# A change to a kernel

A Trainium2 kernel in raw Bass. Each change is traced through the code before it is run; then its result is given, and at the end why.

## The inputs

The reference program's inputs, by name, type and shape:

~~~text
x: float32 [4, 256, 256]
ctx_512: float32 [4, 256, 64]
L0_attn_Wq: float32 [256, 256]
L0_attn_Wk: float32 [256, 256]
L0_attn_Wv: float32 [256, 256]
L0_attn_Wo: float32 [256, 256]
L0_attn_rms_w: float32 [256]
L0_xattn_W_k: float32 [64, 64]
L0_xattn_b_k: float32 [64]
L0_xattn_ln_gamma: float32 [256]
L0_xattn_ln_beta: float32 [256]
L0_ffn_Wr: float32 [256, 8]
L0_ffn_We: float32 [8, 256, 256]
L0_ffn_be: float32 [8, 256]
~~~

## The kernel

This version passes the check below. Parts that the changes do not touch are left out, as marked.

~~~python
from contextlib import ExitStack
import numpy as np
import concourse.bass as bass
from concourse import mybir
F32 = mybir.dt.float32
F32R = mybir.dt.float32r
U32 = mybir.dt.uint32
ALU = mybir.AluOpType
ACT = mybir.ActivationFunctionType
AX_X = mybir.AxisListType.X
P = 128
B, T, D = 4, 256, 256
TILES = T // P
KC = D // P
H, DH = 16, 16
GROUPS = H * DH // P
PAIRS = 4
QUADS = H // 4
ROT = DH // 4
DC = 64
E, TOP = 8, 2
UNITS = TILES * E // 2
EARLY = 6
LN_EPS, RMS_EPS, SIM_EPS = 1e-5, 1e-5, 1e-6
SIM_SCALE = T ** -0.5
FRONT_STEPS, BACK_STEPS = 2, 14
C_IDENT = 0
C_COS = C_IDENT + P
C_SIN = C_COS + TILES * ROT
C_KDEC = C_SIN + TILES * 2 * ROT
C_QDEC = C_KDEC + H
C_PAR = C_QDEC + GROUPS * P
C_BLOCK = C_PAR + 4
C_IOTA = C_BLOCK + P
C_ALL = C_IOTA + E
# ... lines 36 to 59 left out
class Count:
    def __init__(self, each):
        self.each, self.n, self.i = each, 0, 0
    def begin(self, i):
        self.i, self.n = i, 0
    def tick(self):
        self.n += 1
        return 1
    def now(self):
        return self.i * self.each + self.n
def decoder_layer(nc, x, ctx, wq, wk, wv, wo, rms_w, w_k, b_k, ln_gamma, ln_beta, wr, we, be,
                  consts, decay, out):
    with ExitStack() as stack:
        def sb(name, shape, dt=F32):
            return stack.enter_context(nc.sbuf_tensor(name, shape, dt))
        def sem(name):
            return stack.enter_context(nc.semaphore(name))
# ... lines 77 to 80 left out
        w_o = sb("w_o", [P, KC, D])
        rms_col = sb("rms_col", [P, KC])
        w_ctx = sb("w_ctx", [DC, DC])
        w_ctxT = sb("w_ctxT", [DC, DC])
        b_ctx = sb("b_ctx", [DC, 1])
        gam = sb("gam", [P, T])
        bet = sb("bet", [P, T])
        w_r = sb("w_r", [P, KC, E])
        w_r_s = sb("w_r_hi_lo", [P, KC, 2, E], F32R)
        w_e = sb("w_e", [P, KC, E * D])
        w_e_s = [sb(f"w_e_{n}", [P, KC, E * D], F32R) for n in ("hi", "lo")]
        b_e = sb("b_e", [E, D])
        nhalf = sb("nhalf", [P, 2])
        act_warm = sb("act_warm", [P, 2])
        onescol = sb("onescol", [P, 1])
        ident = cst[:, C_IDENT:C_IDENT + P]
        xin = sb("xin", [P, TILES, D])
        xres = sb("xres", [P, TILES, D])
        cin = sb("cin", [P, TILES, DC])
        ctxT = sb("ctxT", [DC, T])
        kvT = sb("kvT", [DC, T])
        kv = sb("kv", [P, TILES, DC])
        stats = [sb(f"stats{n}", [P, TILES, 6]) for n in range(4)]
        mv = [sb(f"mv{n}", [P, TILES, 2]) for n in range(4)]
# ... lines 105 to 121 left out
        rms_rs = sb("rms_rs", [P, TILES])
        x1 = sb("x1", [P, TILES, D])
        pT = sb("pT", [P, KC, T])
        pkvT = sb("pkvT", [DC, T])
        sim_b = sb("sim_b", [P, TILES])
        z = sb("z", [P, TILES, T])
        zg = sb("zg", [P, TILES, T])
# ... lines 129 to 144 left out
        gw = sb("gw", [P, TOP, TILES])
        gpart = sb("gpart", [P, TOP, TILES, E])
        gate = sb("gate", [P, TILES, E])
        gateT = sb("gateT", [E, T])
        biases = sb("biases", [P, TILES, D])
        acc = sb("acc", [P, TILES, D])
        outb = sb("outb", [P, TILES, D])
        bank = [stack.enter_context(nc.psum_tensor(f"bank{n}", [P, 512], F32)) for n in range(6)]
        ebank = [stack.enter_context(nc.psum_tensor(f"ebank{n}", [P, 512], F32)) for n in range(2)]
        def is_last(b):
            return isinstance(b, int) and b == B - 1
        def expert_bank(b, u):
            if isinstance(b, int) and b == B - 2 and u >= EARLY:
                return bank[5 if u == 6 else 0]
            return bank[u] if 2 <= u < (EARLY if is_last(b) else 4) else ebank[(u + 1) % 2]
        s_x, s_ctx = sem("x_loaded"), sem("ctx_loaded")
        s_cst, s_dec, s_wo, s_wx, s_gb, s_wr, s_be = (
            sem(f"{n}_loaded") for n in ("consts", "decay", "wo", "wctx", "gamma_beta", "wr", "be"))
        s_wqkv = [sem(f"{n}_loaded") for n in ("wq", "wk", "wv")]
        s_we = [sem(f"we{k}_loaded") for k in range(KC)]
        s_const = sem("pool_consts_ready")
        s_hi, s_lo = sem("weights_high_parts"), sem("weights_low_parts")
        s_wqkv_hi, s_wqkv_lo = sem("wqkv_high_parts"), sem("wqkv_low_parts")
        v_front, v_back = sem("vector_front_step"), sem("vector_back_step")
        s_wo_scaled = sem("wo_scaled")
        s_wctxT_ps, s_wctxT = sem("wctxT_in_psum"), sem("wctxT_ready")
# ... lines 171 to 174 left out
        s_nT = [sem(f"ln{n}_T_on_sbuf") for n in (1, 2, 3)]
# ... lines 176 to 185 left out
        s_c_ps, s_c = sem("context_step_in_psum"), sem("context_step_on_sbuf")
        s_pk_ps, s_pk = sem("pkv_in_psum"), sem("pkv_on_sbuf")
        s_sim = sem("similarity_in_psum")
        s_sv, s_sr, s_sb = sem("sim_variance"), sem("sim_rstd"), sem("sim_shift")
        s_z, s_nm, s_ez, s_x2 = (sem("sim_normalized"), sem("sim_negmax"), sem("sim_exp"), sem("x2_ready"))
        s_lg, s_lg_read, s_gd, s_ge, s_gate = sem("logits"), sem("logits_read"), sem("gate_difference"), sem("gate_exp"), sem("gates_ready")
        s_gT_ps, s_gT, s_gb_ps, s_gb_sb, s_acc = (sem("gatesT_in_psum"), sem("gatesT_on_sbuf"),
                                         sem("expert_bias_in_psum"), sem("expert_bias_on_sbuf"), sem("biases_added"))
        s_ex, s_exd = sem("expert_pair_in_psum"), sem("expert_products_added")
        s_st0, s_st1 = sem("tile0_stored"), sem("tile1_stored")
        block = stack.enter_context(nc.Block())
        def passes(eng, body):
            body(0, True, False, False)
            body(1, True, True, False)
            with eng.Fori(2, B) as i:
                body(i, True, True, True)
            body(B, False, True, True)
            body(B + 1, False, False, True)
        @block.sync
        def _(sp):
            def load_x(i):
                sp.dma_start(xin[:], x[i].rearrange("(t p) d -> p t d", p=P)).then_inc(s_x, 16)
            load_x(0)
            for n, w in enumerate((wq, wk, wv)):
                sp.dma_start(w_qkv[:, :, n * D:(n + 1) * D], w.rearrange("(c p) n -> p c n", p=P)).then_inc(s_wqkv[n], 16)
            sp.dma_start(dec[:], decay.rearrange("p (h n) -> p h n", h=H)).then_inc(s_dec, 16)
            sp.dma_start(w_o[:], wo.rearrange("(c p) n -> p c n", p=P)).then_inc(s_wo, 16)
            for c in range(KC):
                sp.dma_start(rms_col[:, c:c + 1], rms_w[c * P:(c + 1) * P].rearrange("(p a) -> p a", a=1)).then_inc(s_wo, 16)
            for c in range(KC):
                sp.dma_start(w_e[:, c].rearrange("p (e f) -> p e f", e=E),
                             we.rearrange("e (c p) f -> p c e f", p=P)[:, c]).then_inc(s_we[c], 16)
            sp.dma_start(gam[:], ln_gamma.partition_broadcast(P)).then_inc(s_gb, 16)
            sp.dma_start(bet[:], ln_beta.partition_broadcast(P)).then_inc(s_gb, 16)
            sp.dma_start(w_r[:], wr.rearrange("(c p) e -> p c e", p=P)).then_inc(s_wr, 16)
            sp.dma_start(b_e[:], be).then_inc(s_be, 16)
            def body(i, front, back, rest):
                if front and back:
                    sp.wait_ge(s_norm[0], TILES * i)
                    sp.wait_ge(s_xres, i)
                    load_x(i)
                    sp.wait_ge(s_c_ps, 3 * (i - 1) + 1)
                    sp.dma_start(cin[:], ctx[i].rearrange("(t p) d -> p t d", p=P)).then_inc(s_ctx, 16)
                for t, done in ((0, s_st0), (1, s_st1)):
                    if rest:
                        b = i - 2
                        sp.wait_ge(s_exd, TILES * E * (b + 1) - 1 + t)
                        sp.dma_start(out[b].rearrange("(t p) d -> p t d", p=P)[:, t, :], outb[:, t, :]).then_inc(done, 16)
            passes(sp, body)
            sp.wait_ge(s_st0, 16 * B)
            sp.wait_ge(s_st1, 16 * B)
        @block.gpsimd
        def _(pool):
            nc.gpsimd.memset(nhalf[:], -0.5).then_inc(s_const, 1)
            nc.gpsimd.memset(onescol[:], 1.0).then_inc(s_const, 1)
            nc.gpsimd.memset(vpad[:], 0.0).then_inc(s_const, 1)
            pool.wait_ge(s_const, 3)
            def rsqrt(dst, src, i, ready, done, each=1):
                pool.wait_ge(ready, each * (i + 1))
                nc.gpsimd.tensor_tensor(dst[:], src[:], nhalf[:], ALU.pow).then_inc(done, 1)
            def body(i, front, back, rest):
                if back:
                    rsqrt(rs[1], ve[1], i - 1, s_var[1], s_rstd[1])
                if front:
                    rsqrt(rs[0], ve[0], i, s_var[0], s_rstd[0])
                if back:
                    rsqrt(rs[3], ve[3], i - 1, s_sv, s_sr)
                for t in range(TILES if front else 0):
                    pool.wait_ge(s_qk, TILES * i + t + 1)
                    v = qk[:, t, :].rearrange("p (h a r) -> p h a r", a=2, r=DH // 2)
                    for a in range(2):
                        at = C_SIN + (t * 2 + a) * ROT
                        sin = cst[:, at:at + ROT].unsqueeze(1).to_broadcast([P, 2 * H, ROT])
                        nc.gpsimd.tensor_tensor(rot_b[:, t, :, a, :], v[:, :, 1 - a, 0:ROT], sin,
                                                ALU.mult).then_inc(s_rb, 1)
                if front:
                    pool.wait_ge(s_rot, TILES * i + 1)
                    kdec = cst[:, C_KDEC:C_KDEC + H].unsqueeze(2).to_broadcast([P, H, DH])
                    nc.gpsimd.tensor_tensor(kd[:].rearrange("p (h d) -> p h d", h=H),
                                            qk[:, 0, D:].rearrange("p (h d) -> p h d", h=H), kdec,
                                            ALU.mult).then_inc(s_kd, 1)
                if back:
                    rsqrt(rs[2], ve[2], i - 1, s_var[2], s_rstd[2])
                if front and not back:
                    for c in range(KC):
                        pool.wait_ge(s_hi, 1 + c + 1)
                        nc.gpsimd.tensor_tensor(w_e_s[1][:, c], w_e[:, c], w_e_s[0][:, c].bitcast(F32),
                                                ALU.subtract).then_inc(s_lo, 1)
                if front:
                    rsqrt(rms_rs, rms_ve, i, s_rms_var, s_rms_rstd, TILES)
            passes(pool, body)
        @block.scalar
        def _(act):
            act.dma_start(cst[:], consts).then_inc(s_cst, 16)
            act.dma_start(cin[:], ctx[0].rearrange("(t p) d -> p t d", p=P)).then_inc(s_ctx, 16)
            act.dma_start(w_ctx[:], w_k).then_inc(s_wx, 16)
            act.dma_start(b_ctx[:], b_k.rearrange("(p a) -> p a", a=1)).then_inc(s_wx, 16)
            act.wait_ge(s_const, 1)
            act.activation(act_warm[:], nhalf[:], ACT.Exp)
            act.wait_ge(s_cst, 16)
            act.wait_ge(s_wx, 32)
            act.wait_ge(s_const, 3)
            def body(i, front, back, rest):
                j = i - 1
                ln3_banks = ebank if front else bank[2:4]
                pkv_banks = bank[2:4] if front else bank[0:2]
                def transposed(n, b, banks, dst):
                    for t in range(TILES):
                        act.wait_ge(s_nT_ps[n], TILES * b + t + 1)
                        act.copy(dst[:, :, t * P:(t + 1) * P],
                                 banks[t][:, 0:D].rearrange("p (c n) -> p c n", c=KC)).then_inc(s_nT[n], 1)
                def values_queries_keys(t):
                    act.wait_ge(s_qkv_ps, TILES * i + t + 1)
                    act.copy(qk[:, t, :], bank[t][:]).then_inc(s_qk, 1)
                    vp = vpad[:, t].rearrange("p (k a) n -> p k (a n)", a=2)
                    for a in range(2):
                        o = nc.scalar.copy(vp[:, :, a * 48:a * 48 + DH],
                                           bank[2 + t][:, 0:D].rearrange("p (k a n) -> p k a n", a=2, n=DH)[:, :, a, :])
                    o.then_inc(s_v, 1)
                def softmax_exp(t):
                    act.wait_ge(s_nm, TILES * j + t + 1)
                    act.activation(ez[:, t], zb[:, t], ACT.Exp, bias=nmax[:, t:t + 1],
                                   accum_out=esum[:, t:t + 1]).then_inc(s_ez, 1)
                def head_queries(t):
                    act.wait_ge(s_qkT_ps, TILES * i + t + 1)
                    act.copy(kT[:, t], bank[t][:, D:].rearrange("p (g n) -> p g n", g=GROUPS))
                    for k in range(4):
                        o = act.activation(qx[:, t, :, k, :], bank[t][:, 0:D].rearrange("p (g n) -> p g n", g=GROUPS),
                                           ACT.Copy, scale=cst[:, C_PAR + k:C_PAR + k + 1])
                    o.then_inc(s_qkT, 1)
                def attention_out(t):
                    act.wait_ge(s_at_ps, TILES * i + t + 1)
                    src = bank[t][:, 0:D].rearrange("p (g n) -> p g n", g=GROUPS)
                    act.activation(sqT[:, t], src, ACT.Square)
                    act.copy(attT[:, t], src).then_inc(s_at, 1)
                if back:
                    transposed(1, j, bank[4:6], pT)
                def high_weights(n):
                    act.wait_ge(s_wqkv[n], 16)
                    act.copy(w_qkv_s[0][:, :, n * D:(n + 1) * D], w_qkv[:, :, n * D:(n + 1) * D]).then_inc(s_wqkv_hi, 1)
                if front and not back:
                    high_weights(0)
                if front:
                    transposed(0, i, bank[0:2], h1T[0])
                if front and not back:
                    high_weights(1)
                    high_weights(2)
                    act.wait_ge(s_wctxT_ps, 1)
                    act.copy(w_ctxT[:], bank[4][0:DC, 0:DC]).then_inc(s_wctxT, 1)
                if back:
                    for t in range(TILES):
                        act.wait_ge(s_pk_ps, TILES * j + t + 1)
                        act.activation(pkvT[:, t * P:(t + 1) * P], pkv_banks[t][0:DC, 0:P], ACT.Copy,
                                       scale=SIM_SCALE).then_inc(s_pk, 1)
                if front:
                    act.wait_ge(s_c_ps, 3 * i + 1)
                    act.copy(ctxT[:], bank[5][0:DC, 0:T]).then_inc(s_c, 1)
                    act.wait_ge(s_x, 16 * (i + 1))
                    if back:
                        act.wait_ge(s_x1, TILES * i)
                    act.copy(xres[:], xin[:]).then_inc(s_xres, 1)
                if back:
                    act.wait_ge(s_sb, i)
                    for t in range(TILES):
                        act.activation(z[:, t], bank[4][:, t * T:(t + 1) * T], ACT.Identity, bias=sim_b[:, t:t + 1],
                                       scale=rs[3][:, t:t + 1]).then_inc(s_z, 1)
                if front:
                    values_queries_keys(0)
                    act.wait_ge(s_c_ps, 3 * i + 2)
                    act.activation(kvT[:], bank[5][0:DC, 0:T], ACT.Identity, bias=b_ctx[:]).then_inc(s_c, 1)
                for t in range(TILES if back else 0):
                    softmax_exp(t)
                if front:
                    values_queries_keys(1)
                    head_queries(0)
                    act.wait_ge(s_c_ps, 3 * i + 3)
                    act.copy(kv[:], bank[5][:, 0:TILES * DC].rearrange("p (t d) -> p t d", t=TILES)).then_inc(s_c, 1)
                    head_queries(1)
                if front and not back:
                    act.wait_ge(s_wr, 16)
                    act.copy(w_r_s[:, :, 0, :], w_r[:]).then_inc(s_hi, 1)
                    for c in range(KC):
                        act.wait_ge(s_we[c], 16)
                        act.copy(w_e_s[0][:, c], w_e[:, c]).then_inc(s_hi, 1)
                if back:
                    transposed(2, j, ln3_banks, h3T[0])
# ... lines 372 to 377 left out
                    attention_out(1)
                if back:
                    act.wait_ge(s_gT_ps, i)
                    act.copy(gateT[:], bank[0][0:E, 0:T]).then_inc(s_gT, 1)
                    act.wait_ge(s_gb_ps, i)
                    if rest:
                        act.wait_ge(s_acc, i - 1)
                    act.copy(biases[:], bank[1][:].rearrange("p (t n) -> p t n", t=TILES)).then_inc(s_gb_sb, 1)
            passes(act, body)
        @block.vector
        def _(dve):
            vf, vb = Count(FRONT_STEPS), Count(BACK_STEPS)
            def ln_stats(n, src, ready):
                for t in range(TILES):
                    nc.vector.bn_stats(stats[n][:, t, :], src(t))
                dve.drain()
                for t in range(TILES):
                    nc.vector.bn_aggr(mv[n][:, t, :], stats[n][:, t, :])
                dve.drain()
                nc.vector.tensor_scalar(ve[n][:], mv[n][:, :, 1], SIM_EPS if n == 3 else LN_EPS, None,
                                        ALU.add).then_inc(ready, 1)
            def ln_apply(n, src, b):
                dve.wait_ge(s_rstd[n], b + 1)
                for t in range(TILES):
                    nc.vector.tensor_scalar(norm[n][:, t, :], src[:, t, :], mv[n][:, t, 0:1], rs[n][:, t:t + 1],
                                            ALU.subtract, ALU.mult).then_inc(s_norm[n], 1)
            def low_parts(n, b, banks, dst):
                for t in range(TILES):
                    dve.wait_ge(s_nT[n], TILES * b + t + 1)
                    cols = slice(t * P, (t + 1) * P)
                    nc.vector.tensor_tensor(dst[1][:, :, cols], banks[t][:, 0:D].rearrange("p (c n) -> p c n", c=KC),
                                            dst[0][:, :, cols].bitcast(F32), ALU.subtract).then_inc(s_nT_lo[n], 1)
            def add_expert(b, t, e, n):
# ... lines 411 to 415 left out
                if last and not (isinstance(b, int) and b == 0):
                    dve.wait_ge(s_st0 if t == 0 else s_st1, 16 * b)
                if n:
                    dve.wait_ge(s_exd, TILES * E * b + n)
                nc.vector.scalar_tensor_tensor(
                    out=outb[:, t, :] if last else acc[:, t, :], in0=expert_bank(b, u)[:, (e % 2) * D:(e % 2 + 1) * D],
                    scalar=gate[:, t, e:e + 1], in1=x2[:, t, :] if e == 0 else acc[:, t, :], op0=ALU.mult,
                    op1=ALU.add).then_inc(s_exd, 1)
            def add_unit(b, u):
                q, t = divmod(u, TILES)
                add_expert(b, t, 2 * q, 2 * u if u > 1 else 0)
                add_expert(b, t, 2 * q + 1, 2 * u + 1)
            def add_biases(b, n):
                dve.wait_ge(s_gb_sb, b + 1)
                dve.wait_ge(s_exd, TILES * E * b + n)
                nc.vector.tensor_tensor(acc[:], acc[:], biases[:], ALU.add).then_inc(s_acc, 1)
                dve.wait_ge(s_acc, b + 1)
            def body(i, front, back, rest):
                j = i - 1
                ln3_banks = ebank if front else bank[2:4]
                pkv_banks = bank[2:4] if front else bank[0:2]
                vf.begin(i)
                vb.begin(j)
                def rotate(t):
                    dve.wait_ge(s_qk, TILES * i + t + 1)
                    rows = qk[:, t, :].rearrange("p (h r) -> p h r", r=DH // 2)[:, :, 0:ROT]
                    cos = cst[:, C_COS + t * ROT:C_COS + (t + 1) * ROT].unsqueeze(1).to_broadcast([P, 4 * H, ROT])
                    ra = rot_a[:, t].rearrange("p h a r -> p (h a) r")
                    rb = rot_b[:, t].rearrange("p h a r -> p (h a) r")
                    nc.vector.tensor_tensor(ra, rows, cos, ALU.mult).then_inc(v_front, vf.tick())
                    dve.wait_ge(v_front, vf.now())
                    dve.wait_ge(s_rb, 2 * (TILES * i + t + 1))
                    nc.vector.tensor_tensor(rows, ra, rb, ALU.add).then_inc(s_rot, 1)
                def softmax_input(t):
                    dve.wait_ge(s_z, TILES * j + t + 1)
                    nc.vector.tensor_tensor(zg[:, t], z[:, t], gam[:], ALU.mult)
                    dve.drain()
                    nc.vector.tensor_tensor_reduce(out=zb[:, t], in0=zg[:, t], in1=bet[:], scale=1.0,
                                                   scalar=-3.0e38, op0=ALU.add, op1=ALU.max,
                                                   accum_out=zmax[:, t:t + 1]).then_inc(v_back, vb.tick())
                    dve.wait_ge(v_back, vb.now())
                    nc.vector.tensor_scalar(nmax[:, t:t + 1], zmax[:, t:t + 1], -1.0, None,
                                            ALU.mult).then_inc(s_nm, 1)
                def residual2(t):
                    dve.wait_ge(s_ez, TILES * j + t + 1)
                    nc.vector.reciprocal(rsum[:, t:t + 1], esum[:, t:t + 1]).then_inc(v_back, vb.tick())
                    dve.wait_ge(v_back, vb.now())
                    nc.vector.scalar_tensor_tensor(out=x2[:, t, :], in0=ez[:, t], scalar=rsum[:, t:t + 1],
                                                   in1=x1[:, t, :], op0=ALU.mult, op1=ALU.add).then_inc(s_x2, 1)
                def decay_scores(t):
                    for n in range(QUADS):
                        dve.wait_ge(s_sc_ps, QUADS * (TILES * i + t) + n + 1)
                        nc.vector.tensor_tensor(probs[:, t, 4 * n:4 * n + 4, :],
                                                bank[2 + n][:].rearrange("p (h n) -> p h n", h=4),
                                                dec[:, 4 * n:4 * n + 4, :], ALU.mult).then_inc(s_sc, 1)
                def route():
# ... lines 472 to 482 left out
                    nc.vector.tensor_copy(idxf[:], idx[:, :, 0:TOP]).then_inc(v_back, vb.tick())
                    dve.wait_ge(v_back, vb.now())
                    iota = cst[:, C_IOTA:C_IOTA + E].unsqueeze(1).to_broadcast([P, TILES, E])
                    for k in range(TOP):
                        nc.vector.tensor_tensor(onehot[:, k], iota, idxf[:, :, k:k + 1].to_broadcast([P, TILES, E]),
                                                ALU.is_equal)
                    dve.wait_ge(s_ge, i)
                    nc.vector.tensor_scalar(gden[:], gexp[:], 1.0, None, ALU.add).then_inc(v_back, vb.tick())
                    dve.wait_ge(v_back, vb.now())
                    nc.vector.reciprocal(gw[:, 0, :], gden[:]).then_inc(v_back, vb.tick())
                    dve.wait_ge(v_back, vb.now())
                    nc.vector.tensor_tensor(gw[:, 1, :], gexp[:], gw[:, 0, :], ALU.mult).then_inc(v_back, vb.tick())
                    dve.wait_ge(v_back, vb.now())
                    for k in range(TOP):
                        nc.vector.tensor_tensor(gpart[:, k], onehot[:, k],
                                                gw[:, k, :].unsqueeze(2).to_broadcast([P, TILES, E]),
                                                ALU.mult).then_inc(v_back, vb.tick())
                    dve.wait_ge(v_back, vb.now())
                    nc.vector.tensor_tensor(gate[:], gpart[:, 0], gpart[:, 1], ALU.add).then_inc(s_gate, 1)
                def late(steady=(), last=()):
                    for u in (steady if front else last) if rest else ():
                        add_unit(i - 2, u)
                        if u == (3 if front else 2):
                            add_biases(i - 2, 2 * (u + 1))
# ... lines 507 to 529 left out
                if front and not back:
                    for n in range(3):
                        dve.wait_ge(s_wqkv_hi, n + 1)
                        nc.vector.tensor_tensor(w_qkv_s[1][:, :, n * D:(n + 1) * D], w_qkv[:, :, n * D:(n + 1) * D],
                                                w_qkv_s[0][:, :, n * D:(n + 1) * D].bitcast(F32),
                                                ALU.subtract).then_inc(s_wqkv_lo, 1)
                    dve.wait_ge(s_cst, 16)
                if back:
                    dve.wait_ge(s_sim, i)
                    ln_stats(3, lambda t: bank[4][:, t * T:(t + 1) * T], s_sv)
                late(steady=(5,), last=(3,))
                if back:
                    dve.wait_ge(s_sr, i)
# ... lines 543 to 577 left out
                                            cst[:, C_BLOCK:C_BLOCK + P].unsqueeze(1).to_broadcast([P, GROUPS, P]),
                                            ALU.mult).then_inc(s_st, 1)
                if front and not back:
                    dve.wait_ge(s_hi, 1)
                    nc.vector.tensor_tensor(w_r_s[:, :, 1, :], w_r[:], w_r_s[:, :, 0, :].bitcast(F32), ALU.subtract).then_inc(s_lo, 1)
                if front:
                    decay_scores(1)
# ... lines 585 to 608 left out
        def _(pe):
            pe.wait_ge(s_cst, 16)
            def split_product(dst, a, b, a_cols, b_cols):
                parts = [(0, 0), (1, 0), (0, 1)]
                for n, (ka, kb) in enumerate(parts):
                    for c in range(KC):
                        mm = pe.matmul(dst, a[ka][:, c, a_cols], b[kb][:, c, b_cols],
                                       start=(n == 0 and c == 0), stop=(n == 2 and c == KC - 1))
                return mm
            def keep_clock(n, dst):
                for _ in range(n):
                    pe.matmul(dst[:], ident, cst[:, 0:512], start=True, stop=True)
            def transposes(n, b, banks):
                for t in range(TILES):
                    pe.wait_ge(s_norm[n], TILES * b + t + 1)
                    for c in range(KC):
                        mm = pe.transpose(banks[t][:, c * P:(c + 1) * P], norm[n][:, t, c * P:(c + 1) * P], ident)
                    mm.then_inc(s_nT_ps[n], 1)
            def body(i, front, back, rest):
                j = i - 1
                ln3_banks = ebank if front else bank[2:4]
                pkv_banks = bank[2:4] if front else bank[0:2]
                first = isinstance(i, int) and i == 0
                def expert_unit(b, u):
                    q, t = divmod(u, TILES)
                    if is_last(b):
                        if u < 2:
                            pe.wait_ge(s_exd, 2 * (UNITS * (b - 1) + u + 5))
                        elif u == 2:
                            pe.wait_ge(s_lg_read, b + 1)
                        elif u >= EARLY:
                            pe.wait_ge(s_exd, 2 * UNITS * b + 3 + t)
                    elif u == 1:
                        pe.wait_ge(s_lg_read, b + 1)
                    elif u in (2, 3):
                        pe.wait_ge(s_x1, TILES * (b + 1) + t + 1)
                    elif isinstance(b, int) and b == B - 2 and u >= EARLY:
                        pass
                    elif u >= 4:
                        pe.wait_ge(s_exd, 2 * (UNITS * b + (u - 4 if u < 6 else u - 2) + 1))
                    split_product(expert_bank(b, u)[:], h3T, w_e_s, slice(t * P, (t + 1) * P),
                                  slice(2 * q * D, 2 * (q + 1) * D)).then_inc(s_ex, 1)
                def qkv(t):
                    pe.wait_ge(s_nT_lo[0], TILES * i + t + 1)
                    cols = slice(t * P, (t + 1) * P)
                    split_product(bank[t][:], h1T, w_qkv_s, cols, slice(0, 2 * D))
                    if first and t == 0:
                        pe.wait_ge(s_wqkv_lo, 3)
                    if t == 0:
                        pe.wait_ge(s_c, 3 * i + 1)
                    split_product(bank[2 + t][:, 0:D], h1T, w_qkv_s, cols, slice(2 * D, 3 * D)).then_inc(s_qkv_ps, 1)
                def scores(t):
                    pe.wait_ge(s_qkT, TILES * i + t + 1)
                    for g in range(GROUPS):
                        for half in range(2):
                            n = 2 * g + half
                            if t > 0:
                                pe.wait_ge(s_sc, QUADS * (TILES * i + t - 1) + n + 1)
                            rows = slice(64 * half, 64 * half + 64)
                            pe.matmul(bank[2 + n][:], kT[rows, t, g, :], qx[rows, t, g, :, :],
                                      start=True, stop=True).then_inc(s_sc_ps, 1)
                def state_product():
                    pe.wait_ge(s_kd, i + 1)
                    for g in range(GROUPS):
                        vg = vpad[:, 0].rearrange("p (k a) n -> p k (a n)", a=2)[:, g * PAIRS:(g + 1) * PAIRS]
                        vg = vg.rearrange("p k (u n) -> p k u n", n=DH)[:, :, 0:4:3, :]
                        mm = pe.matmul(bank[0][:, g * P:(g + 1) * P], kd[:, g * P:(g + 1) * P], vg,
                                       start=True, stop=True)
                    mm.then_inc(s_st_ps, 1)
                def attend(t):
                    if t == 0:
# ... lines 680 to 696 left out
                def project(t):
                    pe.wait_ge(s_at, TILES * i + t + 1)
                    for g in range(GROUPS):
                        mm = pe.matmul(bank[4 + t][:, 0:1], sqT[:, t, g, :], onescol[:],
                                       start=(g == 0), stop=(g == GROUPS - 1))
                    mm.then_inc(s_ss, 1)
                    for g in range(GROUPS):
                        mm = pe.matmul(bank[2 + t][:, 0:D], attT[:, t, g, :], w_o[:, g, :],
                                       start=(g == 0), stop=(g == GROUPS - 1))
                    mm.then_inc(s_y, 1)
                def late(steady=(), last=()):
                    for u in (steady if front else last) if rest else ():
                        if back or u >= EARLY:
                            expert_unit(i - 2, u)
# ... lines 711 to 720 left out
                    transposes(0, i, bank[0:2])
                if back:
                    if rest and front:
                        pe.wait_ge(s_exd, 2 * (UNITS * (i - 2) + 4))
                    pe.wait_ge(s_c, 3 * i)
                    for t in range(TILES):
                        pe.wait_ge(s_nT[1], TILES * j + t + 1)
                        for c in range(TILES):
                            mm = pe.matmul(pkv_banks[t][0:DC, 0:P], kv[:, c, :], pT[:, c, t * P:(t + 1) * P],
                                           start=(c == 0), stop=(c == TILES - 1))
                        mm.then_inc(s_pk_ps, 1)
                late(last=(3,))
                if front:
                    for t in range(TILES):
                        mm = pe.transpose(bank[5][0:DC, t * P:(t + 1) * P], cin[:, t, :], ident)
                    mm.then_inc(s_c_ps, 1)
                if first:
                    pe.wait_ge(s_wx, 32)
                    pe.transpose(bank[4][0:DC, 0:DC], w_ctx[:], ident[0:DC, 0:DC]).then_inc(s_wctxT_ps, 1)
                if back:
                    for t in range(TILES):
                        pe.wait_ge(s_pk, TILES * j + t + 1)
                        mm = pe.matmul(bank[4][:, t * T:(t + 1) * T], pkvT[:, t * P:(t + 1) * P], kvT[:], start=True, stop=True)
                    mm.then_inc(s_sim, 1)
                if first:
                    keep_clock(2, ebank[0])
                late(steady=(6,), last=(4, 5, 6, 7))
                if back and not front:
                    keep_clock(6, bank[1])
                if front:
                    if first:
                        pe.wait_ge(s_wqkv_lo, 2)
                    qkv(0)
                    if first:
                        pe.wait_ge(s_wctxT, 1)
                    pe.matmul(bank[5][0:DC, 0:T], w_ctxT[:], ctxT[:], start=True, stop=True).then_inc(s_c_ps, 1)
                    qkv(1)
                    for t in range(TILES):
                        if t == 0:
                            pe.wait_ge(s_c, 3 * i + 2)
                        pe.wait_ge(s_rot, TILES * i + t + 1)
                        for b in range(2 * GROUPS):
                            mm = pe.transpose(bank[t][:, b * P:(b + 1) * P], qk[:, t, b * P:(b + 1) * P], ident)
                        mm.then_inc(s_qkT_ps, 1)
                        if t == 0:
                            for c in range(TILES):
                                mm = pe.transpose(bank[5][:, c * DC:(c + 1) * DC], kvT[:, c * P:(c + 1) * P], ident[0:DC, 0:DC])
                            mm.then_inc(s_c_ps, 1)
                            late(steady=(7,))
                            if not rest:
                                keep_clock(2, ebank[0])
                if front:
                    pe.wait_ge(s_c, 3 * i + 3)
                    scores(0)
                if back:
                    if front and rest:
                        pe.wait_ge(s_exd, 2 * UNITS * j)
                    transposes(2, j, ln3_banks)
                    if not front:
                        keep_clock(1, bank[1])
                if front:
                    state_product()
                if front:
                    scores(1)
                if back:
                    pe.wait_ge(s_lo, 1 + KC)
                    for t in range(TILES):
                        pe.wait_ge(s_nT_lo[2], TILES * j + t + 1)
                        for n in range(2):
                            for c in range(KC):
                                w = w_r_s[:, c] if n == 0 else w_r_s[:, c, 0]
                                dst = ln3_banks[0][:, t * 2 * E:(t * 2 + 2 - n) * E]
                                mm = pe.matmul(dst, h3T[n][:, c, t * P:(t + 1) * P], w,
                                               start=(n == 0 and c == 0), stop=(n == 1 and c == KC - 1))
                    mm.then_inc(s_lg, 1)
                if front:
                    attend(0)
# ... lines 798 to 801 left out
                    expert_unit(j, 0)
                    expert_unit(j, 1)
                if back:
                    pe.wait_ge(s_be, 16)
                    if not front:
                        pe.wait_ge(s_exd, 2 * UNITS * j)
                    pe.wait_ge(s_gate, i)
                    for t in range(TILES):
                        mm = pe.transpose(bank[0][0:E, t * P:(t + 1) * P], gate[:, t, :], ident)
                    mm.then_inc(s_gT_ps, 1)
                if front:
                    project(1)
                elif back:
                    expert_unit(j, 2)
                if back:
                    pe.wait_ge(s_gT, i)
                    for t in range(TILES):
                        mm = pe.matmul(bank[1][:, t * D:(t + 1) * D], gateT[:, t * P:(t + 1) * P], b_e[:],
                                       start=True, stop=True)
                    mm.then_inc(s_gb_ps, 1)
                if back and not front:
                    for u in range(3, EARLY):
                        expert_unit(j, u)
            passes(pe, body)
_INS = ["x", "ctx_512", "L0_attn_Wq", "L0_attn_Wk", "L0_attn_Wv", "L0_attn_Wo", "L0_attn_rms_w",
        "L0_xattn_W_k", "L0_xattn_b_k", "L0_xattn_ln_gamma", "L0_xattn_ln_beta",
        "L0_ffn_Wr", "L0_ffn_We", "L0_ffn_be"]
def kernel(**inputs):
# ... lines 830 to 835 left out
    for name, value in named:
        a = np.ascontiguousarray(value)
        arrays[f"in_{name}"] = a
        args.append(nc.dram_tensor(f"in_{name}", a.shape, mybir.dt.from_np(a.dtype), kind="ExternalInput").ap())
    args.append(nc.dram_tensor("out_0", (B, T, D), F32, kind="ExternalOutput").ap())
# ... lines 841 to 844 left out
~~~

## The check

Each version is built for the chip and then run in the instruction-level simulator with its race detector on. The run must end, and the outputs must be finite and agree with the reference within bounds. A version can fail by a data race, a semaphore race, a deadlock, NaN or inf, wrong values, a read of memory that it has not written, or a refusal by the build. The simulator fills memory that was never written with NaN and refuses most reads of bytes that still belong to an earlier tile.

## Change 1, to the kernel above

~~~diff
--- before.py
+++ after.py
@@ -23,7 +23,7 @@
 EARLY = 6
 LN_EPS, RMS_EPS, SIM_EPS = 1e-5, 1e-5, 1e-6
 SIM_SCALE = T ** -0.5
-FRONT_STEPS, BACK_STEPS = 2, 14
+FRONT_STEPS, BACK_STEPS = 2, 16
 C_IDENT = 0
 C_COS = C_IDENT + P
 C_SIN = C_COS + TILES * ROT
@@ -81,15 +81,16 @@
         w_o = sb("w_o", [P, KC, D])
         rms_col = sb("rms_col", [P, KC])
         w_ctx = sb("w_ctx", [DC, DC])
-        w_ctxT = sb("w_ctxT", [DC, DC])
-        b_ctx = sb("b_ctx", [DC, 1])
+        w_ctxT = sb("w_ctxT", [DC, TILES * DC])
+        b_ctx = sb("b_ctx", [TILES * DC, 1])
         gam = sb("gam", [P, T])
         bet = sb("bet", [P, T])
         w_r = sb("w_r", [P, KC, E])
         w_r_s = sb("w_r_hi_lo", [P, KC, 2, E], F32R)
         w_e = sb("w_e", [P, KC, E * D])
         w_e_s = [sb(f"w_e_{n}", [P, KC, E * D], F32R) for n in ("hi", "lo")]
-        b_e = sb("b_e", [E, D])
+        b_e = sb("b_e", [P, D])
+        b_e_s = sb("b_e_parts", [P, D], F32R)
         nhalf = sb("nhalf", [P, 2])
         act_warm = sb("act_warm", [P, 2])
         onescol = sb("onescol", [P, 1])
@@ -98,7 +99,7 @@
         xres = sb("xres", [P, TILES, D])
         cin = sb("cin", [P, TILES, DC])
         ctxT = sb("ctxT", [DC, T])
-        kvT = sb("kvT", [DC, T])
+        kvT = sb("kvT", [TILES * DC, T])
         kv = sb("kv", [P, TILES, DC])
         stats = [sb(f"stats{n}", [P, TILES, 6]) for n in range(4)]
         mv = [sb(f"mv{n}", [P, TILES, 2]) for n in range(4)]
@@ -122,7 +123,7 @@
         rms_rs = sb("rms_rs", [P, TILES])
         x1 = sb("x1", [P, TILES, D])
         pT = sb("pT", [P, KC, T])
-        pkvT = sb("pkvT", [DC, T])
+        pkvT = sb("pkvT", [TILES * DC, P])
         sim_b = sb("sim_b", [P, TILES])
         z = sb("z", [P, TILES, T])
         zg = sb("zg", [P, TILES, T])
@@ -145,7 +146,8 @@
         gw = sb("gw", [P, TOP, TILES])
         gpart = sb("gpart", [P, TOP, TILES, E])
         gate = sb("gate", [P, TILES, E])
-        gateT = sb("gateT", [E, T])
+        gate_s = sb("gate_parts", [P, TILES, P], F32R)
+        gateT = sb("gateT", [P, T], F32R)
         biases = sb("biases", [P, TILES, D])
         acc = sb("acc", [P, TILES, D])
         outb = sb("outb", [P, TILES, D])
@@ -164,6 +166,7 @@
         s_we = [sem(f"we{k}_loaded") for k in range(KC)]
         s_const = sem("pool_consts_ready")
         s_hi, s_lo = sem("weights_high_parts"), sem("weights_low_parts")
+        s_be_hi, s_be_lo = sem("biases_high_parts"), sem("biases_low_part")
         s_wqkv_hi, s_wqkv_lo = sem("wqkv_high_parts"), sem("wqkv_low_parts")
         v_front, v_back = sem("vector_front_step"), sem("vector_back_step")
         s_wo_scaled = sem("wo_scaled")
@@ -188,6 +191,7 @@
         s_sim = sem("similarity_in_psum")
         s_sv, s_sr, s_sb = sem("sim_variance"), sem("sim_rstd"), sem("sim_shift")
         s_z, s_nm, s_ez, s_x2 = (sem("sim_normalized"), sem("sim_negmax"), sem("sim_exp"), sem("x2_ready"))
+        s_gate_s = sem("gate_parts_ready")
         s_lg, s_lg_read, s_gd, s_ge, s_gate = sem("logits"), sem("logits_read"), sem("gate_difference"), sem("gate_exp"), sem("gates_ready")
         s_gT_ps, s_gT, s_gb_ps, s_gb_sb, s_acc = (sem("gatesT_in_psum"), sem("gatesT_on_sbuf"),
                                          sem("expert_bias_in_psum"), sem("expert_bias_on_sbuf"), sem("biases_added"))
@@ -218,7 +222,9 @@
             sp.dma_start(gam[:], ln_gamma.partition_broadcast(P)).then_inc(s_gb, 16)
             sp.dma_start(bet[:], ln_beta.partition_broadcast(P)).then_inc(s_gb, 16)
             sp.dma_start(w_r[:], wr.rearrange("(c p) e -> p c e", p=P)).then_inc(s_wr, 16)
-            sp.dma_start(b_e[:], be).then_inc(s_be, 16)
+            sp.wait_ge(s_const, 5)
+            for k in range(3):
+                sp.dma_start(b_e[32 * k:32 * k + E], be).then_inc(s_be, 16)
             def body(i, front, back, rest):
                 if front and back:
                     sp.wait_ge(s_norm[0], TILES * i)
@@ -239,7 +245,9 @@
             nc.gpsimd.memset(nhalf[:], -0.5).then_inc(s_const, 1)
             nc.gpsimd.memset(onescol[:], 1.0).then_inc(s_const, 1)
             nc.gpsimd.memset(vpad[:], 0.0).then_inc(s_const, 1)
-            pool.wait_ge(s_const, 3)
+            nc.gpsimd.memset(b_e[:], 0.0).then_inc(s_const, 1)
+            nc.gpsimd.memset(gate_s[:].bitcast(F32), 0.0).then_inc(s_const, 1)
+            pool.wait_ge(s_const, 5)
             def rsqrt(dst, src, i, ready, done, each=1):
                 pool.wait_ge(ready, each * (i + 1))
                 nc.gpsimd.tensor_tensor(dst[:], src[:], nhalf[:], ALU.pow).then_inc(done, 1)
@@ -279,16 +287,17 @@
             act.dma_start(cst[:], consts).then_inc(s_cst, 16)
             act.dma_start(cin[:], ctx[0].rearrange("(t p) d -> p t d", p=P)).then_inc(s_ctx, 16)
             act.dma_start(w_ctx[:], w_k).then_inc(s_wx, 16)
-            act.dma_start(b_ctx[:], b_k.rearrange("(p a) -> p a", a=1)).then_inc(s_wx, 16)
+            for t in range(TILES):
+                act.dma_start(b_ctx[t * DC:(t + 1) * DC], b_k.rearrange("(p a) -> p a", a=1)).then_inc(s_wx, 16)
             act.wait_ge(s_const, 1)
             act.activation(act_warm[:], nhalf[:], ACT.Exp)
             act.wait_ge(s_cst, 16)
-            act.wait_ge(s_wx, 32)
-            act.wait_ge(s_const, 3)
+            act.wait_ge(s_wx, 48)
+            act.wait_ge(s_const, 5)
             def body(i, front, back, rest):
                 j = i - 1
                 ln3_banks = ebank if front else bank[2:4]
-                pkv_banks = bank[2:4] if front else bank[0:2]
+                pkv_bank = bank[2] if front else bank[0]
                 def transposed(n, b, banks, dst):
                     for t in range(TILES):
                         act.wait_ge(s_nT_ps[n], TILES * b + t + 1)
@@ -331,12 +340,11 @@
                     high_weights(1)
                     high_weights(2)
                     act.wait_ge(s_wctxT_ps, 1)
-                    act.copy(w_ctxT[:], bank[4][0:DC, 0:DC]).then_inc(s_wctxT, 1)
-                if back:
-                    for t in range(TILES):
-                        act.wait_ge(s_pk_ps, TILES * j + t + 1)
-                        act.activation(pkvT[:, t * P:(t + 1) * P], pkv_banks[t][0:DC, 0:P], ACT.Copy,
-                                       scale=SIM_SCALE).then_inc(s_pk, 1)
+                    for t in range(TILES):
+                        act.copy(w_ctxT[:, t * DC:(t + 1) * DC], bank[4][0:DC, 0:DC]).then_inc(s_wctxT, 1)
+                if back:
+                    act.wait_ge(s_pk_ps, i)
+                    act.activation(pkvT[:], pkv_bank[:, 0:P], ACT.Copy, scale=SIM_SCALE).then_inc(s_pk, 1)
                 if front:
                     act.wait_ge(s_c_ps, 3 * i + 1)
                     act.copy(ctxT[:], bank[5][0:DC, 0:T]).then_inc(s_c, 1)
@@ -352,7 +360,7 @@
                 if front:
                     values_queries_keys(0)
                     act.wait_ge(s_c_ps, 3 * i + 2)
-                    act.activation(kvT[:], bank[5][0:DC, 0:T], ACT.Identity, bias=b_ctx[:]).then_inc(s_c, 1)
+                    act.activation(kvT[:], bank[5][:, 0:T], ACT.Identity, bias=b_ctx[:]).then_inc(s_c, 1)
                 for t in range(TILES if back else 0):
                     softmax_exp(t)
                 if front:
@@ -362,6 +370,8 @@
                     act.copy(kv[:], bank[5][:, 0:TILES * DC].rearrange("p (t d) -> p t d", t=TILES)).then_inc(s_c, 1)
                     head_queries(1)
                 if front and not back:
+                    act.wait_ge(s_be, 48)
+                    act.copy(b_e_s[:], b_e[:]).then_inc(s_be_hi, 1)
                     act.wait_ge(s_wr, 16)
                     act.copy(w_r_s[:, :, 0, :], w_r[:]).then_inc(s_hi, 1)
                     for c in range(KC):
@@ -378,7 +388,7 @@
                     attention_out(1)
                 if back:
                     act.wait_ge(s_gT_ps, i)
-                    act.copy(gateT[:], bank[0][0:E, 0:T]).then_inc(s_gT, 1)
+                    act.copy(gateT[:], bank[0][:, 0:T]).then_inc(s_gT, 1)
                     act.wait_ge(s_gb_ps, i)
                     if rest:
                         act.wait_ge(s_acc, i - 1)
@@ -433,7 +443,7 @@
             def body(i, front, back, rest):
                 j = i - 1
                 ln3_banks = ebank if front else bank[2:4]
-                pkv_banks = bank[2:4] if front else bank[0:2]
+                pkv_bank = bank[2] if front else bank[0]
                 vf.begin(i)
                 vb.begin(j)
                 def rotate(t):
@@ -499,6 +509,12 @@
                                                 ALU.mult).then_inc(v_back, vb.tick())
                     dve.wait_ge(v_back, vb.now())
                     nc.vector.tensor_tensor(gate[:], gpart[:, 0], gpart[:, 1], ALU.add).then_inc(s_gate, 1)
+                    dve.wait_ge(s_gate, i)
+                    nc.vector.tensor_copy(gate_s[:, :, 0:E], gate[:]).then_inc(v_back, vb.tick())
+                    nc.vector.tensor_copy(gate_s[:, :, 64:64 + E], gate[:]).then_inc(v_back, vb.tick())
+                    dve.wait_ge(v_back, vb.now())
+                    nc.vector.tensor_tensor(gate_s[:, :, 32:32 + E], gate[:], gate_s[:, :, 0:E].bitcast(F32),
+                                            ALU.subtract).then_inc(s_gate_s, 1)
                 def late(steady=(), last=()):
                     for u in (steady if front else last) if rest else ():
                         add_unit(i - 2, u)
@@ -578,6 +594,8 @@
                                             cst[:, C_BLOCK:C_BLOCK + P].unsqueeze(1).to_broadcast([P, GROUPS, P]),
                                             ALU.mult).then_inc(s_st, 1)
                 if front and not back:
+                    dve.wait_ge(s_be_hi, 1)
+                    nc.vector.tensor_tensor(b_e_s[64:96], b_e[64:96], b_e_s[64:96].bitcast(F32), ALU.subtract).then_inc(s_be_lo, 1)
                     dve.wait_ge(s_hi, 1)
                     nc.vector.tensor_tensor(w_r_s[:, :, 1, :], w_r[:], w_r_s[:, :, 0, :].bitcast(F32), ALU.subtract).then_inc(s_lo, 1)
                 if front:
@@ -627,7 +645,7 @@
             def body(i, front, back, rest):
                 j = i - 1
                 ln3_banks = ebank if front else bank[2:4]
-                pkv_banks = bank[2:4] if front else bank[0:2]
+                pkv_bank = bank[2] if front else bank[0]
                 first = isinstance(i, int) and i == 0
                 def expert_unit(b, u):
                     q, t = divmod(u, TILES)
@@ -721,26 +739,27 @@
                     transposes(0, i, bank[0:2])
                 if back:
                     if rest and front:
-                        pe.wait_ge(s_exd, 2 * (UNITS * (i - 2) + 4))
+                        pe.wait_ge(s_exd, 2 * (UNITS * (i - 2) + 3))
                     pe.wait_ge(s_c, 3 * i)
-                    for t in range(TILES):
-                        pe.wait_ge(s_nT[1], TILES * j + t + 1)
-                        for c in range(TILES):
-                            mm = pe.matmul(pkv_banks[t][0:DC, 0:P], kv[:, c, :], pT[:, c, t * P:(t + 1) * P],
+                    pe.wait_ge(s_nT[1], TILES * i)
+                    for c in range(TILES):
+                        for t in range(TILES):
+                            mm = pe.matmul(pkv_bank[t * DC:(t + 1) * DC, 0:P], kv[:, c, :], pT[:, c, t * P:(t + 1) * P],
                                            start=(c == 0), stop=(c == TILES - 1))
-                        mm.then_inc(s_pk_ps, 1)
+                    mm.then_inc(s_pk_ps, 1)
                 late(last=(3,))
                 if front:
                     for t in range(TILES):
                         mm = pe.transpose(bank[5][0:DC, t * P:(t + 1) * P], cin[:, t, :], ident)
                     mm.then_inc(s_c_ps, 1)
                 if first:
-                    pe.wait_ge(s_wx, 32)
+                    pe.wait_ge(s_wx, 48)
                     pe.transpose(bank[4][0:DC, 0:DC], w_ctx[:], ident[0:DC, 0:DC]).then_inc(s_wctxT_ps, 1)
                 if back:
-                    for t in range(TILES):
-                        pe.wait_ge(s_pk, TILES * j + t + 1)
-                        mm = pe.matmul(bank[4][:, t * T:(t + 1) * T], pkvT[:, t * P:(t + 1) * P], kvT[:], start=True, stop=True)
+                    pe.wait_ge(s_pk, i)
+                    for t in range(TILES):
+                        half = slice(t * DC, (t + 1) * DC)
+                        mm = pe.matmul(bank[4][:, t * T:(t + 1) * T], pkvT[half, :], kvT[half, :], start=True, stop=True)
                     mm.then_inc(s_sim, 1)
                 if first:
                     keep_clock(2, ebank[0])
@@ -752,8 +771,8 @@
                         pe.wait_ge(s_wqkv_lo, 2)
                     qkv(0)
                     if first:
-                        pe.wait_ge(s_wctxT, 1)
-                    pe.matmul(bank[5][0:DC, 0:T], w_ctxT[:], ctxT[:], start=True, stop=True).then_inc(s_c_ps, 1)
+                        pe.wait_ge(s_wctxT, TILES)
+                    pe.matmul(bank[5][:, 0:T], w_ctxT[:], ctxT[:], start=True, stop=True).then_inc(s_c_ps, 1)
                     qkv(1)
                     for t in range(TILES):
                         if t == 0:
@@ -764,7 +783,7 @@
                         mm.then_inc(s_qkT_ps, 1)
                         if t == 0:
                             for c in range(TILES):
-                                mm = pe.transpose(bank[5][:, c * DC:(c + 1) * DC], kvT[:, c * P:(c + 1) * P], ident[0:DC, 0:DC])
+                                mm = pe.transpose(bank[5][:, c * DC:(c + 1) * DC], kvT[0:DC, c * P:(c + 1) * P], ident[0:DC, 0:DC])
                             mm.then_inc(s_c_ps, 1)
                             late(steady=(7,))
                             if not rest:
@@ -802,12 +821,12 @@
                     expert_unit(j, 0)
                     expert_unit(j, 1)
                 if back:
-                    pe.wait_ge(s_be, 16)
+                    pe.wait_ge(s_be_lo, 1)
                     if not front:
                         pe.wait_ge(s_exd, 2 * UNITS * j)
-                    pe.wait_ge(s_gate, i)
-                    for t in range(TILES):
-                        mm = pe.transpose(bank[0][0:E, t * P:(t + 1) * P], gate[:, t, :], ident)
+                    pe.wait_ge(s_gate_s, i)
+                    for t in range(TILES):
+                        mm = pe.transpose(bank[0][:, t * P:(t + 1) * P], gate_s[:, t, :].bitcast(F32), ident)
                     mm.then_inc(s_gT_ps, 1)
                 if front:
                     project(1)
@@ -816,7 +835,7 @@
                 if back:
                     pe.wait_ge(s_gT, i)
                     for t in range(TILES):
-                        mm = pe.matmul(bank[1][:, t * D:(t + 1) * D], gateT[:, t * P:(t + 1) * P], b_e[:],
+                        mm = pe.matmul(bank[1][:, t * D:(t + 1) * D], gateT[:, t * P:(t + 1) * P], b_e_s[:],
                                        start=True, stop=True)
                     mm.then_inc(s_gb_ps, 1)
                 if back and not front:
~~~

### Trace

1. Hunks in order.
 - `BACK_STEPS` goes 14 to 16.
 - `w_ctxT` becomes [64, 128], `b_ctx` [128, 1], `kvT` [128, 256] and `pkvT` [128, 128]. `b_e` becomes [128, 256].
 - New are `b_e_s`, `gate_s` and semaphores `s_be_hi`, `s_be_lo`, `s_gate_s`. `gateT` becomes [128, 256] F32R.
 - SP: waits `s_const` 5, then three `b_e` DMAs. Pool: two more memsets.
 - ScalarE: two `b_ctx` DMAs, thresholds 48 and 5, two `w_ctxT` copies, one `pkvT` activation, 128-row `kvT`, `b_e_s` copy, 128-row `gateT`.
 - VectorE: three gate splits and one bias low part.
 - TensorE: pkv in one bank, wait +4 becomes +3, half-row similarity, 128-row kvT, 128-row gate transpose, F32R bias product.

2. Step count. `route` adds two `vb.tick()` calls, on the copies into `gate_s[:, :, 0:E]` and `gate_s[:, :, 64:64 + E]`; the subtraction increments `s_gate_s`. So 14 + 2 = 16, matching the constant. Part of `route` is left out, but the diff shows no other tick. For j = 0, 1, 3 the base is 0, 16, 48.

3. Constants. Pool increments `s_const` five times, and SP, Pool and ScalarE wait for 5. SP's wait depends only on memsets, so no cycle. Each `b_e` DMA comes after the zeroing; 3 × 16 = 48 meets `s_be` 48. `s_wx` receives 16 + 32 = 48, which both waiters ask for.

4. Bias parts. `act.copy(b_e_s[:], b_e[:])` writes all 128 rows, zeros included. `b_e_s[64:96]` is then reduced in place behind `s_be_hi` 1. PE waits `s_be_lo` 1, and that increment follows both writers. Could VectorE block ScalarE here? ScalarE's copy sits after `head_queries(1)`, immediately before the `s_hi` copy that VectorE already awaited at this place, so the dependency is of the same shape.

5. Gate parts. The copies read `gate` after `s_gate` i. The subtraction reads columns 0:8 after `v_back` has both ticks. Columns 0:8 hold the high part, 32:40 the low part, 64:72 the high part; the rest is zero. Against bias rows high, high, low, the sum is ghi·bhi + glo·bhi + ghi·blo.
 - Is Pool's memset of `gate_s` ordered before VectorE's write? VectorE has no direct `s_const` wait, but waits `s_wqkv_hi`, which ScalarE raises after `act.wait_ge(s_const, 5)`. It closes.
 - Can route of the next pass overwrite `gate_s` while PE transposes it? Router logits come from PE later in its stream. The Trainium skill's TensorE page says matmuls start and complete in program order, so a route that follows `s_lg` follows the old transpose. The `s_lg` wait itself is in the left-out part of `route`; the printed path through `s_gT`, `s_gb_sb` and `add_biases` gives the same order.

6. Gate transpose and bias product. `gate_s[:, t, :].bitcast(F32)` is [128, 128] with an F32 identity, into `bank[0][:, t * P:(t + 1) * P]`. `gateT` is written whole as F32R before `s_gT`. The product has K = 128, M = 128, N = 256, both operands F32R, each written as F32R. PE waits `s_gT` before reusing bank 0. Rows 8 to 127 of bank 0 are newly written. Their older readers were already ordered, since rows 0 to 7 were overwritten there and whole-row reads by ScalarE and VectorE covered those rows.

7. Context path. `w_ctxT` receives two copies, each raising `s_wctxT`, and PE waits for 2. The product fills `bank[5][:, 0:T]`, each half holding the same kvT. Rows 64 to 127 had earlier contents, among them the kv transposes, whose copy is covered by `s_c` 3·i, and the LN transposes, covered by `s_nT[1]` TILES·i. The `ctxT` read is finished by `s_c` 3·i + 1 in `qkv(0)`. ScalarE overwrites `kvT` only after `s_c_ps` 3·i + 2, which PE raises after the similarity products. The transpose narrows to `kvT[0:DC, ...]`.

8. pkv. The loop order is (c0,t0), (c0,t1), (c1,t0), (c1,t1), with outputs in rows 0:64 and 64:128 of one bank. Does the second `start` clear the first group's bits? The Trainium skill's PSUM page confines a `first_mm` clear to the quadrants written, so quadrants 0–1 and 2–3 are separate groups. Column tiles may share a bank in disjoint partitions. The increment is on the final matmul; ScalarE waits `s_pk_ps` i (1, 2, …, 4), then fills every row of `pkvT`.

9. Reduced wait. At i = 2, b = 0, the wait is 6: units 0, 1, 2 are added, which frees bank 2. Bank 3 is unit 3's and is next written by `qkv(1)`. Does anything still order that? `late(steady=(6,))` runs before `qkv` and waits `s_exd` 2·(8b + 6 − 2 + 1) = 10, covering units 0 to 4. At i = 3, b = 1, it is 26. The `pass` branch needs an integer b = 2, reached only in pass i = 4, which is not front. In pass 1 there is no expert wait, but `s_nT[1]` reaches 2 only after normalized x1 exists, so bank 3's projection was read.

10. Pass B. `pkv_bank` is bank 0; ScalarE's read is over at `s_pk`, before unit 7 of b = 2 writes bank 0. `keep_clock(6, bank[1])` no longer follows a pkv read of bank 1. Its last reader is ScalarE's `biases` copy, which precedes `transposed(1, ...)` in ScalarE's FIFO, and PE has waited `s_nT[1]`. It closes.

11. Similarity. `pkvT[half, :]` and `kvT[half, :]` start at partition 0, then 64. Both outputs span 128 partitions of `bank[4]`, columns 0:256 and 256:512, issued back to back with no wait. Operands match in partitions, and values are right because kvT is duplicated. Is there a bank conflict? The same PSUM page says different row tiles may not access one bank at the same time, and that such writes raise a collision on the chip. Before, both products used rows 0:64. This hazard is real on silicon. For the check, the two writes are on one in-order engine and touch disjoint bytes, so no unordered access to the same memory follows from the code; whether the simulator models two row tiles meeting in a bank is not stated.

12. Space. `w_ctxT` +256 B, `b_e_s` +1024, `gate_s` +1024, `pkvT` −512: under 2 KiB per partition. Small.

13. Weighing. Counts, first writers and bank reuse all close. The riskiest new access is the pair of row tiles into `bank[4]`; program order and disjoint columns close it as a memory race, not as a silicon collision. A pass is the likelier forecast, with a bank conflict the main alternative.

Verdict before the run: it passes the check (chance of passing: 64 in 100).

### Result

The version failed with a data race.

~~~text
PsumBankConflict: PSUM bank conflict (core 0): PE WRITE(bank4) and the earlier PE WRITE(bank4) both use PSUM bank 4, partitions 0-31, and nothing orders them: the earlier instruction is PE instruction #122 and engine PE is only synchronized with PE instructions through #119. PSUM collision: two Tensor Engine matmuls from different row tiles (stationary operands at SBUF partitions 0 and 64, tiling mode 64x128) write the same PSUM bank quadrant (partitions 0-127 and 0-127) without ordering. The PE array runs different row tiles of one tiling mode concurrently; on trn2 this is NRT error 1004 (PSUM_COLLISION) at 4 or more fp32 columns per matmul and silently wrong sums at 1-2 columns.
Prior Instruction I-1358 :  PE Matmult wait:S[pkv_on_sbuf]>=1 out=[dt.float32@bank4_set:[[512, 128], [1, 256]]] in=[dt.float32@kvT_set:[[256, 64], [1, 256]], dt.float32@pkvT_set:[[128, 64], [1, 128]]] start_tensor_calc=True stop_tensor_calc=True tile_size=(64, 128) tile_position=(0, 0) 
Current Instruction I-1359 :  PE Matmult out=[dt.float32@bank4_set+256:[[512, 128], [1, 256]]] in=[dt.float32@kvT_set+16384:[[256, 64], [1, 256]], dt.float32@pkvT_set+8192:[[128, 64], [1, 128]]] start_tensor_calc=True stop_tensor_calc=True tile_size=(64, 128) tile_position=(64, 0)  update:S[similarity_in_psum]++1
~~~

## Trying a fix

Step 11 names this fault: I-1358 reads row tile 0 and I-1359 row tile 64, both write `bank4`, and PE, at #122, is synchronized only through #119. The second product must wait for the first one's completion. The printed `scores` halves use different banks.

~~~diff
--- before.py
+++ after.py
@@ -193,4 +193,5 @@
         s_z, s_nm, s_ez, s_x2 = (sem("sim_normalized"), sem("sim_negmax"), sem("sim_exp"), sem("x2_ready"))
         s_gate_s = sem("gate_parts_ready")
+        s_sim0 = sem("similarity_tile0_in_psum")
         s_lg, s_lg_read, s_gd, s_ge, s_gate = sem("logits"), sem("logits_read"), sem("gate_difference"), sem("gate_exp"), sem("gates_ready")
         s_gT_ps, s_gT, s_gb_ps, s_gb_sb, s_acc = (sem("gatesT_in_psum"), sem("gatesT_on_sbuf"),
@@ -760,5 +761,9 @@
                     for t in range(TILES):
                         half = slice(t * DC, (t + 1) * DC)
+                        if t > 0:
+                            pe.wait_ge(s_sim0, i)
                         mm = pe.matmul(bank[4][:, t * T:(t + 1) * T], pkvT[half, :], kvT[half, :], start=True, stop=True)
+                        if t == 0:
+                            mm.then_inc(s_sim0, 1)
                     mm.then_inc(s_sim, 1)
                 if first:
~~~

Passes 1 to 4 each raise `s_sim0` once before waiting for `i`, so the wait can always be met and orders the first row tile's write before the second's. `s_sim` keeps its count. Later `scores` writes to bank 4 follow `s_qkT`, which ScalarE raises after reading the similarity. The remaining risk is a fault hidden behind this one, in the padded gate transpose or the F32R bias product; both close on paper, so a pass is likely. Chance of passing: 82 in 100.

The patched version passed the check.

The run confirms that ordering the two products removes the conflict and that nothing hidden behind it fails the check; the patched version was not run on a chip. In the message #122 is the first product, I-1358, and not the place of the second. The patch cures the fault: PE holds the second product until the first completes. It keeps the stacked layout and gives up the two products' overlap. Separate banks, as in `scores`, are another cure, provided that the second bank is free.

## Why change 1 failed

The Trainium skill's PSUM page gives the rule: TensorE writes from different row tiles of one tiling mode must not meet in one bank and quadrant unordered. Before the change `pkvT` and `kvT` had 64 rows, so both products used the first row tile and queue order was enough. A chip would be harmed too: the page gives error 1004 at four or more fp32 columns, and each product here has 256. The chip itself was not run.

The trace in hindsight. Step 11 went wrong. It found the two row tiles in `bank[4]`, cited the rule and the collision, then closed the matter with "the two writes are on one in-order engine and touch disjoint bytes". Matmuls start and complete in program order, but different row tiles run concurrently, so that order does not separate their PSUM writes. Nor do disjoint columns.

It also left open whether the simulator models this; the result shows that it does and counts it as a data race. Step 13 repeated the dismissal and forecast a pass. The patched version keeps both row tiles in the bank and passes with a wait on `s_sim0` between them.

Step 8 holds: the pkv outputs differ by column tile, in disjoint partitions, with the same stationary rows. The counts in steps 2, 3, 9 and 12 recount correctly.

To carry over. When a change moves matmul operands to a second row tile (a new start partition such as 64), check that matmuls of different row tiles of one tiling mode do not write one PSUM bank and quadrant unless a wait or an explicit drain orders them; PE issue order and disjoint columns do not count.
